# A change to a kernel

A Trainium2 kernel in Tile. Each change is traced through the code before it is run; then its result is given, and at the end why.

## The inputs

From the reference program:

~~~python
kernel_name = 'mk_gnn_preln_d1_gnn_r8_ce48a6'
_drawn_inputs = setup_inputs
def setup_inputs(seed: int=0):
    np.random.seed(seed)
    _w = jnp.asarray
    def _rec_inputs():
        import jax
        import jax.numpy as jnp
        _gk = jax.random.key(seed)
        x = -0.000202 + 1 * jax.random.normal(jax.random.fold_in(_gk, 1), (12500, 128), jnp.float32)
        src = jax.random.randint(jax.random.fold_in(_gk, 2), (400000,), 0, 12500, jnp.int32)
        dst = jax.random.randint(jax.random.fold_in(_gk, 3), (400000,), 0, 12500, jnp.int32)
        _o = jnp.argsort(dst, stable=True)
        src = src[_o]
        dst = dst[_o]
        edge_attr_32 = 0.000196303 + 1.00016 * jax.random.normal(jax.random.fold_in(_gk, 11), (400000, 32), jnp.float32)
        return (x, src, dst, edge_attr_32)
    x, src, dst, edge_attr_32 = _rec_inputs()
    def _L0_gnn_setup():
        import jax, jax.numpy as jnp
        import numpy as np
        N, E = (6250, 100000)
        ND, ED, OD = (128, 32, 128)
        key = jax.random.key(seed)
        ks = jax.random.split(key, 12)
        inp = {'x': jax.random.normal(ks[0], (N, ND), dtype=jnp.float32), 'ei': jax.random.randint(ks[1], (2, E), 0, N, dtype=jnp.int64), 'ea': jax.random.normal(ks[2], (E, ED), dtype=jnp.float32), 'w1': jax.random.normal(ks[3], (2 * ND + ED, OD), dtype=jnp.float32) / np.sqrt(2 * ND + ED), 'b1': jnp.zeros((OD,), dtype=jnp.float32), 'w2': jax.random.normal(ks[4], (OD, OD), dtype=jnp.float32) / np.sqrt(OD), 'b2': jnp.zeros((OD,), dtype=jnp.float32), 'w_ih': jax.random.normal(ks[5], (OD, 3 * ND), dtype=jnp.float32) / np.sqrt(OD), 'b_ih': jnp.zeros((3 * ND,), dtype=jnp.float32), 'w_hh': jax.random.normal(ks[6], (ND, 3 * ND), dtype=jnp.float32) / np.sqrt(ND), 'b_hh': jnp.zeros((3 * ND,), dtype=jnp.float32)}
        return inp
    _L0_gnn_all = _L0_gnn_setup()
    _L0_gnn_in = {k: v for k, v in _L0_gnn_all.items() if k in ('w1', 'b1', 'w2', 'b2', 'w_ih', 'b_ih', 'w_hh', 'b_hh')}
    del _L0_gnn_all
    return {'x': x, 'src': src, 'dst': dst, 'edge_attr_32': edge_attr_32, 'L0_gnn_w1': _L0_gnn_in['w1'], 'L0_gnn_b1': _L0_gnn_in['b1'], 'L0_gnn_w2': _L0_gnn_in['w2'], 'L0_gnn_b2': _L0_gnn_in['b2'], 'L0_gnn_w_ih': _L0_gnn_in['w_ih'], 'L0_gnn_b_ih': _L0_gnn_in['b_ih'], 'L0_gnn_w_hh': _L0_gnn_in['w_hh'], 'L0_gnn_b_hh': _L0_gnn_in['b_hh']}
def setup_inputs(seed=0):
    import zlib
    import numpy as np
    out = dict(_drawn_inputs(seed))
    spreads = {'L0_gnn_b1': (0.0, 0.1),
     'L0_gnn_b2': (0.0, 0.1),
     'L0_gnn_b_ih': (0.0, 0.766),
     'L0_gnn_b_hh': (0.0, 0.8)}
    factors = {}
    for name, (base, spread) in spreads.items():
        noise = np.random.default_rng([zlib.crc32(name.encode()), seed]).standard_normal(out[name].shape)
        drawn = base * np.exp(spread * noise) if base else spread * noise
        out[name] = jnp.asarray(drawn.astype(out[name].dtype))
    for name, factor in factors.items():
        out[name] = (out[name] * factor).astype(out[name].dtype)
    return out
~~~

## The kernel

This version passes the check below.

~~~python
from contextlib import ExitStack
import concourse.bass as bass
import concourse.tile as tile
from concourse import mybir
from concourse._compat import with_exitstack
from concourse.masks import make_identity
F32 = mybir.dt.float32
F16 = mybir.dt.float16
I32 = mybir.dt.int32
U8 = mybir.dt.uint8
BF16 = mybir.dt.bfloat16
ET = mybir.EngineType
AF = mybir.ActivationFunctionType
ALU = mybir.AluOpType
AX = mybir.AxisListType
N, E, D, DE = 12500, 400000, 128, 32
T = E // 128
SUP = 20
GRP = 4
GPS = SUP // GRP
SUP0 = T % SUP
NS = T // SUP + 1
W = 128 - DE
V = 36
LAST = N - W
NT = -(-N // 128)
NFULL = N // 128
BAT = (4,) + (8,) * 11 + (NFULL - 92, 1)
RAW = 20
GBUFS = 19
EARLY = 11
PLACE = 8
LOAD = 32
STEP = {"act": 4, "dve": 4, "sp": 2}
SPREAD = {"act": 30, "dve": 46, "sp": 12}
NR = 12672
H_AT = 16512
SCALE = 16.0
ROW = 512
FREE, HOLD = -1, -2
@with_exitstack
def tile_gnn(ctx: ExitStack, tc: tile.TileContext, x, src, srcT, dstT, eaT, w1, b1, w2T, b2,
             wih, bih, whh, bhh, out):
    nc = tc.nc
    ctx.enter_context(tc.manual_schedule())
    const = ctx.enter_context(tc.tile_pool(name="const", bufs=1))
    hT_all = const.tile([128, N], F32, name="hT_all")
    h_bytes = hT_all.bitcast(U8)
    gp = ctx.enter_context(tc.tile_pool(name="gp", bufs=GBUFS))
    p2 = ctx.enter_context(tc.tile_pool(name="p2", bufs=2))
    p4 = ctx.enter_context(tc.tile_pool(name="p4", bufs=8))
    p3i = ctx.enter_context(tc.tile_pool(name="p3i", bufs=3))
    early = ExitStack()
    ge = early.enter_context(tc.tile_pool(name="ge", bufs=EARLY, side="right"))
    ps2 = ctx.enter_context(tc.tile_pool(name="ps2", bufs=2, space=bass.MemoryType.PSUM))
    ps1 = ctx.enter_context(tc.tile_pool(name="ps1", bufs=1, space=bass.MemoryType.PSUM))
    dram = ctx.enter_context(tc.tile_pool(name="dram", bufs=1, space=bass.MemoryType.DRAM))
    groups = []
    def tiles(k):
        return (0 if k == 0 else SUP0 + (k - 1) * SUP, SUP0 + k * SUP)
    for k in range(NS):
        t, end = tiles(k)
        while t < end:
            n = min(GRP, end - t)
            groups.append((k, t, n))
            t += n
    NG = len(groups)
    first = {}
    last = {}
    for g, (k, t, n) in enumerate(groups):
        first.setdefault(k, g)
        last[k] = g
    JOBS0 = 2 * EARLY + GBUFS
    BEGIN = {"act": JOBS0, "dve": JOBS0, "sp": JOBS0}
    mode, order = {}, {}
    for m, n in SPREAD.items():
        order[m] = []
    for m, n in SPREAD.items():
        lo = BEGIN[m] + 30
        for i in range(n):
            g = lo + int((i + 0.5) * (NG - 4 - lo) / n)
            while g in mode:
                g += 1
            mode[g] = m
            order[m].append(g)
    CH = PLACE * SUP
    src_i = {}
    def indices(c):
        if c * CH < T:
            n = min(CH, T - c * CH)
            src_i[c] = p3i.tile([128, CH], I32, name="src_i")
            nc.sync.dma_start(src_i[c][:, :n], srcT[:, c * CH:c * CH + n])
    indices(0)
    NPL = -(-NS // PLACE)
    dst_i = {}
    def dst_tile(c):
        if c >= NPL:
            return
        t0, t1 = tiles(c * PLACE)[0], tiles(min(NS, (c + 1) * PLACE) - 1)[1]
        dst_i[c] = p3i.tile([128, PLACE * SUP], I32, name="dst_i", bufs=2)
        nc.sync.dma_start(dst_i[c][:, :t1 - t0], dstT[:, t0:t1])
    ident = const.tile([128, 128], F32, name="ident")
    make_identity(nc, ident)
    ident_bf = const.tile([128, 128], BF16, name="ident_bf")
    nc.vector.tensor_copy(ident_bf, ident)
    unscale = const.tile([128, 128], F16, name="unscale")
    nc.vector.tensor_scalar(unscale, ident, 1.0 / SCALE, None, op0=ALU.mult)
    iota = const.tile([128, V], F16, name="iota")
    nc.gpsimd.iota(iota, pattern=[[1, V]], base=0, channel_multiplier=0,
                   allow_small_or_imprecise_dtypes=True)
    A = dram.tile([N, 2 * D], F16, name="A")
    stats = [dram.tile([NT * 128, 1], F32, name=f"stats{i}") for i in range(2)]
    S = dram.tile([NR, D + 1], F32, name="S")
    G = {}
    def early_group(g):
        return g < EARLY or EARLY + GBUFS <= g < 2 * EARLY + GBUFS
    taker, rings = {}, {True: [], False: []}
    for g in range(NG):
        if g not in mode:
            ring = rings[early_group(g)]
            size = EARLY if early_group(g) else GBUFS
            taker[g] = ring[-size] if len(ring) >= size else -1
            ring.append(g)
    def gather(g):
        if g >= NG:
            return
        if g in mode:
            return
        k, t0, n = groups[g]
        pool = ge if early_group(g) else gp
        G[g] = pool.tile([128, GRP, D], F32, name="G")
        table = x if g < RAW else A
        rows = G[g] if g < RAW else G[g].bitcast(F16)
        for j in range(n):
            c, i = divmod(t0 + j, CH)
            nc.gpsimd.indirect_dma_start(
                out=rows[:, j, :], out_offset=None, in_=table,
                in_offset=bass.IndirectOffsetOnAxis(ap=src_i[c][:, i:i + 1], axis=0))
    for g in range(RAW):
        gather(g)
    def sub(k, j):
        shift = max(0, tiles(k)[0] * 128 * N // E - LAST)
        return min(max(j * GRP * 128 * N // E - 8 + shift, 0), W - V)
    offs = const.tile([128, 2, SUP], F32, name="offs")
    OHB = [[const.tile([128, GRP, W], F32, name=f"OH{j}_{i}") for i in range(2)]
           for j in range(GPS)]
    for j in range(GPS):
        for i, k in enumerate((1, NS - 1)):
            nc.vector.memset(offs[:, i, j * GRP:(j + 1) * GRP], float(sub(k, j)))
            nc.vector.memset(OHB[j][i], 0.0)
    w1a = const.tile([128, D], F32, name="w1a")
    nc.scalar.dma_start(w1a, w1[0:128, :])
    eps = const.tile([128, 1], F32, name="eps")
    nc.vector.memset(eps, 1e-5)
    ones = const.tile([1, 128], F32, name="ones")
    nc.vector.memset(ones, 1.0)
    brow = const.tile([33, 512], F32, name="brow")
    nc.vector.memset(brow, 0.0)
    TOT = [const.tile([128, 2 * W], F32, name=f"TOT{i}") for i in range(2)]
    DEG = [const.tile([33, 2 * W], F32, name=f"DEG{i}") for i in range(2)]
    for i in range(2):
        nc.vector.memset(TOT[i], 0.0)
        nc.vector.memset(DEG[i], 0.0)
        nc.vector.memset(DEG[i][32:33, :W], 1.0)
    def bn(pool, xs, P, n):
        b = pool.tile([128, SUP, 6], F32, name="bn")
        mv = pool.tile([128, SUP, 2], F32, name="mv")
        for j in range(n):
            nc.vector.bn_stats(b[:P, j, :], xs(j))
        for j in range(n):
            nc.vector.bn_aggr(mv[:P, j, :], b[:P, j, :])
        return mv
    def bn_sqrt(pool, mv, P, n):
        s = pool.tile([128, SUP], F32, name="s")
        nc.scalar.activation(s[:P, :n], mv[:P, :n, 1], AF.Sqrt, bias=eps[:P, :])
        return mv, s
    def bn_fin(pool, st, mvs, P, n):
        mv, s = mvs
        y = pool.tile([128, SUP], F32, name="y")
        nc.vector.reciprocal(y[:P, :n], s[:P, :n])
        v = pool.tile([128, SUP], F32, name="v")
        nc.vector.tensor_scalar(v[:P, :n], mv[:P, :n, 1], 1e-5, -0.5, op0=ALU.add, op1=ALU.mult)
        nc.vector.tensor_tensor(v[:P, :n], v[:P, :n], y[:P, :n], op=ALU.mult)
        nc.vector.tensor_tensor(v[:P, :n], v[:P, :n], y[:P, :n], op=ALU.mult)
        nc.vector.scalar_tensor_tensor(st[:P, :n, 0], v[:P, :n], 1.5, y[:P, :n],
                                       op0=ALU.add, op1=ALU.mult)
        nc.vector.scalar_tensor_tensor(st[:P, :n, 1], mv[:P, :n, 0], -1.0, st[:P, :n, 0],
                                       op0=ALU.mult, op1=ALU.mult)
    def relu_norm(o, xi, st):
        nc.scalar.activation(o, xi, AF.Relu, bias=st[:, 1:2], scale=st[:, 0:1])
    st_all = const.tile([128, NT, 2], F32, name="st_all")
    nc.vector.memset(st_all[:, NFULL, :], 0.0)
    with tc.tile_pool(name="pp", bufs=3) as pp:
        bats = [(sum(BAT[:b]), n) for b, n in enumerate(BAT)]
        xs = {}
        def PB(b):
            return 128 if bats[b][0] < NFULL else N - NFULL * 128
        def nodes(t, i0, n, P):
            return t[i0 * 128:i0 * 128 + n * P, :].rearrange("(i p) f -> p i f", p=P)
        def load(b):
            if b < len(bats):
                i0, n = bats[b]
                P = PB(b)
                xs[b] = pp.tile([128, 8, D], F32, name="xs", bufs=5)
                nc.sync.dma_start(xs[b][:P, :n, :], nodes(x, i0, n, P))
        mvs, asb = {}, {}
        def stat(b):
            if b < len(bats):
                i0, n = bats[b]
                mvs[b] = bn(pp, lambda j: xs[b][:PB(b), j, :], PB(b), n)
        def sqr(b):
            if b < len(bats):
                mvs[b] = bn_sqrt(pp, mvs[b], PB(b), bats[b][1])
        def fin(b):
            if b < len(bats):
                i0, n = bats[b]
                bn_fin(pp, st_all[:, i0:i0 + n, :], mvs.pop(b), PB(b), n)
        for b in range(5):
            load(b)
        w1b = const.tile([128, D], F32, name="w1b")
        nc.sync.dma_start(w1b, w1[128:256, :])
        wih_s = const.tile([128, 3 * D], F32, name="wih_s")
        nc.sync.dma_start(wih_s, wih)
        whh_s = const.tile([128, 3 * D], F32, name="whh_s")
        nc.sync.dma_start(whh_s, whh)
        w2T_s = const.tile([128, D], F32, name="w2T_s")
        nc.sync.dma_start(w2T_s, w2T)
        b2_s = const.tile([128, 1], F32, name="b2_s")
        nc.sync.dma_start(b2_s, b2.rearrange("(f o) -> f o", o=1))
        rows = const.tile([1, 6 * D + D], F32, name="rows")
        nc.sync.dma_start(rows[:, 0:384], bih.rearrange("(o f) -> o f", o=1))
        nc.sync.dma_start(rows[:, 384:768], bhh.rearrange("(o f) -> o f", o=1))
        nc.sync.dma_start(rows[:, 768:896], b1.rearrange("(o f) -> o f", o=1))
        RW = []
        for i in range(3):
            r = const.tile([128, D], F32, name=f"RW{i}")
            nc.sync.dma_start(r[W:128, :], w1[256:288, :])
            RW.append(r)
        indices(1)
        base_d = const.tile([1, NS - 1], I32, name="base_d")
        nc.sync.dma_start(base_d, dstT[0:1, SUP0::SUP])
        dst_tile(0)
        stat(0)
        sqr(0)
        fin(0)
        stat(1)
        sqr(1)
        chunks = [(b, c) for b, (i0, n) in enumerate(bats) for c in range(0, n, 4)]
        def chunk(q):
            b, c = chunks[q]
            i0, n = bats[b]
            return b, i0, c, min(n, c + 4), PB(b), (i0 + c) * 128
        pts, pas = {}, {}
        NC = len(chunks)
        for q in range(NC + 3):
            if q < NC:
                b, i0, c, e, P, n0 = chunk(q)
                if c == 0:
                    stat(b + 2)
                    fin(b + 1)
            if 1 <= q <= NC:
                b, i0, c, e, P, n0 = chunk(q - 1)
                pts[q - 1] = ps2.tile([128, 512], F32, name="oh")
                for j in range(c, e):
                    nc.tensor.transpose(pts[q - 1][:, (j - c) * P:(j - c + 1) * P],
                                        xs[b][:P, j, :], ident[:P, :P])
                if e == bats[b][1]:
                    load(b + 5)
            if q >= 3:
                b, i0, c, e, P, n0 = chunk(q - 3)
                if c == 0:
                    asb[b] = pp.tile([128, 8, 2 * D], F16, name="asb", bufs=2)
                hi, lo = asb[b][:P, c:e, :D], asb[b][:P, c:e, D:]
                pa = pas.pop(q - 3)[:P, :e - c, :]
                nc.scalar.activation(hi, pa, AF.Copy, scale=SCALE)
            if q < NC:
                b, i0, c, e, P, n0 = chunk(q)
                for j in range(c, e):
                    relu_norm(xs[b][:P, j, :], xs[b][:P, j, :], st_all[:P, i0 + j, :])
                if e == bats[b][1]:
                    sqr(b + 2)
            if 1 <= q <= NC:
                b, i0, c, e, P, n0 = chunk(q - 1)
                copy = nc.scalar.copy if q % 4 == 0 else nc.vector.tensor_copy
                copy(hT_all[:, n0:n0 + (e - c) * P], pts.pop(q - 1)[:, :(e - c) * P])
            if q >= 3:
                b, i0, c, e, P, n0 = chunk(q - 3)
                nc.vector.scalar_tensor_tensor(lo, pa, SCALE, hi, op0=ALU.mult,
                                               op1=ALU.subtract)
                if e == bats[b][1]:
                    nc.sync.dma_start(nodes(A, i0, e, P), asb[b][:P, :e, :])
            if 2 <= q <= NC + 1:
                b, i0, c, e, P, n0 = chunk(q - 2)
                pas[q - 2] = ps2.tile([128, GRP, D], F32, name="pre")
                for j in range(c, e):
                    nc.tensor.matmul(pas[q - 2][:P, j - c, :],
                                     hT_all[:, n0 + (j - c) * P:n0 + (j - c + 1) * P], w1a,
                                     start=True, stop=True)
        pt = ps2.tile([128, 512], F32, name="oh")
        stT = pp.tile([NT, 2, 128], F32, name="stT", bufs=1)
        for i in range(2):
            nc.tensor.transpose(pt[:NT, i * 128:(i + 1) * 128], st_all[:, :, i], ident)
        nc.vector.tensor_copy(stT.rearrange("i c p -> i (c p)"), pt[:NT, :256])
        for i in range(2):
            nc.sync.dma_start(stats[i].rearrange("(i p) o -> i (p o)", p=128), stT[:, i, :])
    p3 = ctx.enter_context(tc.tile_pool(name="p3", bufs=3, reuse_waits="tile"))
    base_f = const.tile([1, NS], F32, name="base_f")
    nc.vector.tensor_copy(base_f[:, 1:], base_d)
    nc.vector.memset(base_f[:, 0:1], 0.0)
    nc.vector.tensor_scalar(base_f, base_f, float(LAST), 0.0, op0=ALU.min, op1=ALU.max)
    base_i = const.tile([1, NS], I32, name="base_i")
    nc.vector.tensor_copy(base_i, base_f)
    base_b = const.tile([128, NS], F32, name="base_b")
    pm = ps1.tile([128, 512], F32, name="misc")
    nc.tensor.matmul(pm[:, :NS], ones, base_f, start=True, stop=True)
    nc.vector.tensor_copy(base_b, pm[:, :NS])
    dloc = const.tile([128, T], F16, name="dloc")
    lim = const.tile([128, 2, NPL], F32, name="lim")
    def place(c):
        if c >= NPL:
            return
        k0, k1 = c * PLACE, min(NS, (c + 1) * PLACE)
        t0, t1 = tiles(k0)[0], tiles(k1 - 1)[1]
        df = p2.tile([128, PLACE * SUP], F32, name="dst_f")
        nc.vector.tensor_copy(df[:, :t1 - t0], dst_i.pop(c)[:, :t1 - t0])
        if k0 == 0:
            nc.vector.tensor_copy(dloc[:, :SUP0], df[:, :SUP0])
        kb = max(k0, 1)
        tb = tiles(kb)[0]
        nc.vector.tensor_tensor(
            dloc[:, tb:t1].rearrange("p (k t) -> p k t", t=SUP),
            df[:, tb - t0:t1 - t0].rearrange("p (k t) -> p k t", t=SUP),
            base_b[:, kb:k1, None].to_broadcast([128, k1 - kb, SUP]), op=ALU.subtract)
        if k0 == 0:
            nc.vector.tensor_tensor(dloc[:, :SUP0], dloc[:, :SUP0], offs[:, 0, :SUP0],
                                    op=ALU.subtract)
        ke = min(k1, NS - 1)
        te = tb + (ke - kb) * SUP
        v = dloc[:, tb:te].rearrange("p (k t) -> p k t", t=SUP)
        nc.vector.tensor_tensor(v, v, offs[:, 0:1, :].to_broadcast([128, ke - kb, SUP]),
                                op=ALU.subtract)
        if ke < k1:
            nc.vector.tensor_tensor(dloc[:, te:t1], dloc[:, te:t1], offs[:, 1, :],
                                    op=ALU.subtract)
        nc.vector.tensor_reduce(lim[:, 0, c:c + 1], dloc[:, t0:t1], AX.X, ALU.max)
        nc.vector.tensor_reduce(lim[:, 1, c:c + 1], dloc[:, t0:t1], AX.X, ALU.min)
    place(0)
    dst_tile(1)
    b1b = const.tile([128, D], F32, name="b1b")
    pm = ps1.tile([128, 512], F32, name="nd")
    nc.tensor.matmul(pm[:, :D], ones, rows[:, 768:896], start=True, stop=True)
    nc.vector.tensor_copy(b1b, pm[:, :D])
    w2ih = const.tile([128, 3 * D], F32, name="w2ih")
    delta_r = const.tile([1, NS - 1], F32, name="delta_r")
    delta_c = const.tile([1, NS - 1], F32, name="delta_c")
    delta_i = const.tile([1, NS - 1], I32, name="delta_i")
    def node_setup():
        nc.vector.tensor_tensor(delta_r, base_f[:, 1:], base_f[:, :-1], op=ALU.subtract)
        nc.vector.tensor_scalar(delta_c, delta_r, float(W), 0.0, op0=ALU.min, op1=ALU.max)
        nc.vector.tensor_copy(delta_i, delta_c)
        pm = ps1.tile([128, 512], F32, name="nd")
        nc.tensor.matmul(pm[:, :384], w2T_s, wih_s, start=True, stop=True)
        nc.vector.tensor_copy(w2ih, pm[:, :384])
        pm = ps1.tile([128, 512], F32, name="misc")
        nc.tensor.matmul(pm[0:1, :384], b2_s, wih_s, start=True, stop=True)
        nc.vector.tensor_copy(brow[0:1, :384], pm[0:1, :384])
        nc.vector.tensor_tensor(rows[:, 0:256], rows[:, 0:256], rows[:, 384:640], op=ALU.add)
        nc.vector.tensor_copy(brow[32:33, 0:384], rows[:, 0:384])
        nc.vector.tensor_copy(brow[32:33, 384:512], rows[:, 640:768])
    flag = const.tile([1, 1], I32, name="flag")
    def check_windows():
        m = const.tile([128, 2], F32, name="lim1")
        nc.vector.tensor_reduce(m[:, 0:1], lim[:, 0, :], AX.X, ALU.max)
        nc.vector.tensor_reduce(m[:, 1:2], lim[:, 1, :], AX.X, ALU.min)
        bad = const.tile([128, 2], F32, name="bad")
        nc.vector.tensor_scalar(bad[:, 0:1], m[:, 0:1], float(V - 1), None, op0=ALU.is_gt)
        nc.vector.tensor_scalar(bad[:, 1:2], m[:, 1:2], 0.0, None, op0=ALU.is_lt)
        one = const.tile([128, 1], F32, name="one")
        nc.vector.tensor_tensor(one, bad[:, 0:1], bad[:, 1:2], op=ALU.max)
        pm = ps1.tile([128, 512], F32, name="misc")
        nc.tensor.transpose(pm[0:1, :128], one, ident)
        f = const.tile([1, 4], F32, name="flags")
        nc.vector.tensor_reduce(f[:, 0:1], pm[0:1, :128], AX.X, ALU.max)
        nc.vector.tensor_tensor(delta_r, delta_r, delta_c, op=ALU.not_equal)
        nc.vector.tensor_reduce(f[:, 1:2], delta_r, AX.X, ALU.max)
        nc.vector.tensor_scalar(f[:, 2:3], base_f[:, NS - 1:NS], float(LAST), None,
                                op0=ALU.not_equal)
        nc.vector.tensor_reduce(f[:, 3:4], f[:, 0:3], AX.X, ALU.max)
        nc.vector.tensor_copy(flag, f[:, 3:4])
    Ls, xw, hT, regs, dcol, OH, RT, HE, SEG = ({} for _ in range(9))
    def fetch(k):
        if k >= NS:
            return
        t0, t1 = tiles(k)
        Ls[k] = p3.tile([128, SUP * 128], F32, name="L", bufs=2)
        nc.sync.dma_start(Ls[k][W:128, :(t1 - t0) * 128], eaT[:, t0 * 128:t1 * 128])
    def fetch_window(k):
        if k >= NS:
            return
        b = nc.sync.value_load(base_i[0:1, k:k + 1], min_val=0, max_val=LAST)
        regs[k] = b
        xw[k] = p4.tile([W, D], F32, name="xw")
        nc.sync.dma_start(xw[k], x[bass.ds(b, W), :])
        dcol[k] = p4.tile([W, GPS], F32, name="dcol")
    def window(k):
        if k >= NS:
            return
        b = nc.scalar.value_load(base_i[0:1, k:k + 1], min_val=0, max_val=LAST)
        hT[k] = p4.tile([128, W], F32, name="hT")
        nc.scalar.copy(hT[k], hT_all[:, bass.ds(b, W)])
        yield
        pm = ps1.tile([128, 512], F32, name="misc")
        nc.tensor.matmul(pm[:W, :D], hT[k], w1b, start=True, stop=True)
        yield
        nc.vector.tensor_tensor(RW[k % 3][:W, :], pm[:W, :D], b1b[:W, :], op=ALU.add)
    def onehot(g):
        if g >= NG:
            return
        k, t0, n = groups[g]
        j = g - first[k]
        o = sub(k, j)
        if o != sub(1, j):
            nc.vector.memset(OHB[j][k % 2], 0.0)
        OH[g] = OHB[j][k % 2]
        nc.vector.tensor_tensor(
            OH[g][:, :n, o:o + V], dloc[:, t0:t0 + n, None].to_broadcast([128, n, V]),
            iota[:, None, :].to_broadcast([128, n, V]), op=ALU.is_equal)
    def raw_h(g):
        if g < RAW:
            for j in range(groups[g][2]):
                relu_norm(G[g][:, j, :], G[g][:, j, :], HE[g][:, j, :])
    def raw_stats(g):
        if g < RAW:
            n = groups[g][2]
            HE[g] = bn_sqrt(p2, bn(p2, lambda j: G[g][:, j, :], 128, n), 128, n)
    def raw_fin(g):
        if g < RAW:
            n = groups[g][2]
            st = p2.tile([128, GRP, 2], F32, name="st_raw", bufs=4)
            bn_fin(p2, st[:, :n, :], HE[g], 128, n)
            HE[g] = st
    PT, PP = {}, {}
    def flip(g):
        if g >= NG:
            return
        k, t0, n = groups[g]
        PT[g] = ps2.tile([128, 512], F32, name="oh")
        for j in range(n):
            nc.tensor.transpose(PT[g].bitcast(BF16)[:W, j * 128:(j + 1) * 128],
                                OH[g].bitcast(BF16)[:, j, 1::2], ident_bf)
    def unflip(g):
        if g >= NG:
            return
        k, t0, n = groups[g]
        c0 = (t0 - tiles(k)[0]) * 128
        nc.scalar.activation(Ls[k][:W, c0:c0 + n * 128], PT.pop(g).bitcast(BF16)[:W, :n * 128], AF.Copy,
                             accum_out=dcol[k][:, g - first[k]:g - first[k] + 1])
        if g < RAW:
            pt = ps1.tile([128, 512], F32, name="misc")
            for j in range(n):
                nc.tensor.transpose(pt[:, j * 128:(j + 1) * 128], G[g][:, j, :], ident)
            hT = p3.tile([128, 512], F32, name="hTe", bufs=2)
            nc.vector.tensor_copy(hT[:, :n * 128], pt[:, :n * 128])
            HE[g] = hT
    def pre(g):
        if g >= NG:
            return
        k, t0, n = groups[g]
        c0 = (t0 - tiles(k)[0]) * 128
        PP[g] = ps2.tile([128, GRP, D], F32, name="pre")
        rows = g not in HE
        if rows:
            parts = G.pop(g).bitcast(F16)
            for i in range(2):
                nc.tensor.matmul(PP[g][:, :n, :], unscale, parts[:, :n, i * D:(i + 1) * D],
                                 start=i == 0, stop=False)
        for j in range(n):
            nc.tensor.matmul(PP[g][:, j, :], Ls[k][:, c0 + j * 128:c0 + (j + 1) * 128],
                             RW[k % 3], start=not rows, stop=rows and j == n - 1)
            if not rows:
                nc.tensor.matmul(PP[g][:, j, :], HE[g][:, j * 128:(j + 1) * 128], w1a,
                                 start=False, stop=True)
    def relu(g):
        if g >= NG:
            return
        n = groups[g][2]
        RT[g] = p3.tile([128, GRP, D], F32, name="R", bufs=3)
        nc.scalar.activation(RT[g][:, :n, :], PP.pop(g)[:, :n, :], AF.Relu)
        G.pop(g, None)
        HE.pop(g, None)
    def seg(g):
        k, t0, n = groups[g]
        if g == first[k]:
            SEG[k] = ps2.tile([128, 512], F32, name="seg")
        for j in range(n):
            o = 0 if g == first[k] and j == 0 else sub(k, g - first[k])
            e = W if g == first[k] and j == 0 else o + V
            nc.tensor.matmul(SEG[k][:, o:e], RT[g][:, j, :], OH[g][:, j, o:e],
                             start=(g == first[k] and j == 0), stop=(g == last[k] and j == n - 1))
        RT.pop(g)
        OH.pop(g)
    def carry(k, pm):
        cur, prv = TOT[k % 2], TOT[(k + 1) % 2]
        dcur, dprv = DEG[k % 2], DEG[(k + 1) % 2]
        if k == 0:
            nc.vector.tensor_copy(cur[:, :W], SEG[k][:, :W])
            nc.vector.tensor_copy(dcur[0:1, :W], pm[0:1, :W])
        else:
            d = nc.vector.value_load(delta_i[0:1, k - 1:k], min_val=0, max_val=W)
            nc.vector.tensor_tensor(cur[:, :W], SEG[k][:, :W], prv[:, bass.ds(d, W)], op=ALU.add)
            nc.vector.tensor_tensor(dcur[0:1, :W], pm[0:1, :W], dprv[0:1, bass.ds(d, W)],
                                    op=ALU.add)
    def gates_mm(pn, S, dg, hT):
        nc.tensor.matmul(pn[:W, :], dg, brow, start=True, stop=False)
        yield
        nc.tensor.matmul(pn[:W, 0:256], hT, whh_s[:, 0:256], start=False, stop=False)
        nc.tensor.matmul(pn[:W, 384:512], hT, whh_s[:, 256:384], start=False, stop=False)
        yield
        nc.tensor.matmul(pn[:W, 0:384], S, w2ih, start=False, stop=True)
    def gates(pn, xi, hT=None, h=None):
        rz = p2.tile([W, 256], F32, name="rz")
        nc.scalar.activation(rz, pn[:W, 0:256], AF.Sigmoid)
        yield 3
        t = p2.tile([W, D], F32, name="t")
        nc.vector.tensor_tensor(t, rz[:, 0:128], pn[:W, 384:512], op=ALU.mult)
        yield 1
        nc.vector.tensor_tensor(t, t, pn[:W, 256:384], op=ALU.add)
        yield 2
        if h is None:
            h = pn[:W, 256:384]
            nc.tensor.transpose(h, hT, ident)
        nn = p2.tile([W, D], F32, name="nn")
        nc.scalar.activation(nn, t, AF.Tanh)
        yield 2
        d = p2.tile([W, D], F32, name="d")
        nc.vector.tensor_tensor(d, h, nn, op=ALU.subtract)
        yield FREE
        o = p2.tile([W, D], F32, name="o")
        nc.vector.tensor_tensor(o, xi, nn, op=ALU.add)
        yield 1
        nc.vector.tensor_tensor(d, d, rz[:, 128:256], op=ALU.mult)
        yield 1
        nc.vector.tensor_tensor(o, o, d, op=ALU.add)
        yield o
    def node(k):
        ng = last[k] - first[k] + 1
        ds1 = p2.tile([W, 1], F32, name="ds1")
        nc.vector.tensor_reduce(ds1, dcol[k][:, :ng], AX.X, ALU.add)
        yield 1
        pn = ps1.tile([128, 512], F32, name="nd")
        nc.tensor.matmul(pn[0:1, :W], ds1, ident[:W, :W], start=True, stop=True)
        yield 2
        carry(k, pn)
        yield 2
        yield HOLD
        pn = ps1.tile([128, 512], F32, name="nd")
        for _ in gates_mm(pn, TOT[k % 2][:, :W], DEG[k % 2][:, :W], hT[k]):
            yield 1
        yield 2
        for o in gates(pn, xw[k], hT=hT[k]):
            yield o if isinstance(o, int) else 0
        yield 8
        nc.sync.dma_start(out[bass.ds(regs[k], W), :], o)
    pj = []
    late = ExitStack()
    by_hand = [g for m in ("sp", "act", "dve") for g in order[m]]
    NJ = len(by_hand)
    NSP = len(order["sp"])
    place_of = const.tile([NJ, 2], F32, name="place_of")
    for i, (to_sp, to_others) in enumerate(((ROW, 4), (0, H_AT))):
        nc.vector.memset(place_of[:, i:i + 1], float(to_others))
        nc.vector.memset(place_of[:NSP, i:i + 1], float(to_sp))
    A_bytes = A.bitcast(U8).rearrange("n f -> (n f)")
    at = const.tile([NJ, GRP * 128], I32, name="at")
    def job_indices(r):
        t0 = groups[by_hand[r]][1]
        nc.sync.dma_start(at[r:r + 1, :], src[t0 * 128:(t0 + GRP) * 128].rearrange(
            "(o e) -> o e", o=1))
    def one_by_one(m, g):
        k, t0, n = groups[g]
        et = {"act": ET.Activation, "dve": ET.DVE, "sp": ET.SP}[m]
        r = by_hand.index(g)
        if m == "sp":
            G[g] = pj[0].tile([128, GRP, D], F32, name="G_sp")
            rows = G[g].bitcast(U8)
        else:
            HE[g] = pj[0].tile([128, GRP * 128], F32, name=f"HE_{m}")
            he = HE[g].bitcast(U8)
        for e0 in range(0, n * 128, LOAD):
            low, high = (0, ROW * (N - 1)) if m == "sp" else (H_AT, H_AT + 4 * (N - 1))
            _, vals = nc.values_load_multi_w_load_instructions(
                at[r:r + 1, e0:e0 + LOAD], engines=[et], min_val=low, max_val=high,
                skip_runtime_bounds_check_because="src holds numbers of nodes")
            for i, v in enumerate(vals):
                e = e0 + i
                if m == "act":
                    nc.scalar.copy(he[:, e * 4:e * 4 + 4], h_bytes[:, bass.ds(v - H_AT, 4)])
                elif m == "dve":
                    nc.vector.tensor_reduce(he[:, e * 4:e * 4 + 4],
                                            h_bytes[:, bass.ds(v - H_AT, 4), None],
                                            AX.X, ALU.max)
                else:
                    nc.sync.dma_start(rows[e % 128:e % 128 + 1, e // 128, :],
                                      A_bytes[bass.ds(v, ROW)].rearrange("(o f) -> o f", o=1))
                if i % STEP[m] == STEP[m] - 1:
                    yield
    jobs = {}
    for m, gl in order.items():
        start = BEGIN[m]
        for g in gl:
            end = g - (8 if m == "sp" else 4)
            jobs.setdefault(start, []).append((m, g, end - start))
            start = end
    live = {}
    PH = 4
    def run_jobs(g, phase):
        if g == JOBS0 and phase == 0:
            early.close()
            pj.append(late.enter_context(tc.tile_pool(name="pj", bufs=2, side="right")))
        if phase == 0:
            for m, q, span in jobs.get(g, ()):
                steps = groups[q][2] * 128 // STEP[m]
                live[m] = [one_by_one(m, q), g, span, steps, 0]
        for m, job in list(live.items()):
            it, start, span, steps, done = job
            want = -(-steps * ((g - start) * PH + phase + 1) // (span * PH))
            while job[4] < want:
                job[4] += 1
                if next(it, "end") == "end":
                    del live[m]
                    break
    asked = [RAW]
    def gathers(g):
        while asked[0] < NG and (asked[0] in mode or taker[asked[0]] < g + 2):
            gather(asked[0])
            asked[0] += 1
    def run(it):
        for _ in it:
            pass
    gathers(0)
    fetch_window(0)
    fetch(0)
    fetch_window(1)
    fetch(1)
    fetch_window(2)
    run(window(0))
    run(window(1))
    for g in range(6):
        if g < 5:
            onehot(g)
        raw_stats(g)
        if g >= 1:
            raw_fin(g - 1)
            raw_h(g - 1)
        if 4 <= g:
            pre(g - 4)
        if 1 <= g < 5:
            flip(g - 1)
        if 2 <= g < 5:
            unflip(g - 2)
    relu(0)
    nodes_left = []
    windows_left = []
    def step_nodes(g):
        late_by = len(nodes_left) - 2
        ahead = 0
        for q in list(nodes_left):
            it, wait, free = q
            if wait == HOLD:
                wait = HOLD if g < RAW - 6 or ahead else 0
            elif wait > 1 and late_by <= 0:
                wait -= 1
            else:
                wait = next(it, None)
                if wait is None:
                    nodes_left.remove(q)
                elif wait == FREE:
                    q[2], wait = True, 0
            q[1] = wait
            if not q[2]:
                ahead += 1
                if wait != HOLD or ahead == 2:
                    break
    for g in range(NG):
        k, t0, n = groups[g]
        j = g - first[k]
        gathers(g)
        if j == 0:
            if k == 1:
                fetch(2)
            fetch_window(k + 3)
            if k:
                windows_left.append(window(k + 1))
                nodes_left.append([node(k - 1), 0, False])
        if j == 3:
            fetch(k + 2)
        if j == 0 and k % PLACE == 1:
            indices(k // PLACE + 2)
        if j == 0 and k % PLACE == 3:
            place(k // PLACE + 1)
            dst_tile(k // PLACE + 2)
        if g == NG - 40:
            check_windows()
        for r in range(3 * g, min(3 * g + 3, NJ)):
            job_indices(r)
        if g == JOBS0 - 2:
            nc.vector.tensor_scalar(at, at, place_of[:, 0:1], place_of[:, 1:2],
                                    op0=ALU.mult, op1=ALU.add)
        def step(left):
            if next(left[0], "end") == "end":
                left.pop(0)
        def other(phase):
            run_jobs(g, phase)
            if windows_left and phase % 2 == 0:
                step(windows_left)
            for _ in range(max(1, 2 * len(nodes_left) - 3)):
                step_nodes(g)
        other(0)
        raw_fin(g + 5)
        raw_stats(g + 6)
        onehot(g + 5)
        flip(g + 4)
        raw_h(g + 5)
        other(1)
        unflip(g + 3)
        pre(g + 2)
        other(2)
        relu(g + 1)
        seg(g)
        if g == 0:
            node_setup()
        other(3)
    nodes_left.append([node(NS - 1), 0, False])
    for it, _, _ in nodes_left:
        run(it)
    late.close()
    fb = ctx.enter_context(tc.tile_pool(name="fb", bufs=1, side="right"))
    def general_setup():
        z = fb.tile([128, 11 * (D + 1)], F32, name="z")
        nc.vector.memset(z, 0.0)
        Sv = S.rearrange("(p r) f -> p (r f)", p=128)
        for i in range(9):
            nc.sync.dma_start(Sv[:, i * 11 * (D + 1):(i + 1) * 11 * (D + 1)], z)
        low = fb.tile([128, 128], F32, name="low")
        nc.gpsimd.iota(low, pattern=[[-1, 128]], base=0, channel_multiplier=1,
                       allow_small_or_imprecise_dtypes=True)
        nc.vector.tensor_scalar(low, low, 0.0, None, op0=ALU.is_gt)
        spare = fb.tile([128, 1], F32, name="spare")
        nc.gpsimd.iota(spare, pattern=[[1, 1]], base=N, channel_multiplier=1,
                       allow_small_or_imprecise_dtypes=True)
        return low, spare
    def rows_of(o, table, idx):
        nc.gpsimd.indirect_dma_start(
            out=o, out_offset=None, in_=table,
            in_offset=bass.IndirectOffsetOnAxis(ap=idx[:, 0:1], axis=0))
    def general_edges(i, low, spare):
        isrc = fb.tile([128, 1], I32, name="isrc")
        nc.sync.dma_start(isrc, srcT[:, bass.ds(i, 1)])
        idst = fb.tile([128, 1], I32, name="idst")
        nc.sync.dma_start(idst, dstT[:, bass.ds(i, 1)])
        ea = fb.tile([128, 128], F32, name="ea")
        nc.sync.dma_start(ea[W:128, :], eaT[:, bass.ds(i * 128, 128)])
        parts = fb.tile([128, 2 * D], F16, name="parts")
        rows_of(parts, A, isrc)
        xd = fb.tile([128, D], F32, name="xd")
        rows_of(xd, x, idst)
        sd = [fb.tile([128, 1], F32, name=f"sd{i}") for i in range(2)]
        for i in range(2):
            rows_of(sd[i], stats[i], idst)
        nc.scalar.activation(xd, xd, AF.Relu, bias=sd[1], scale=sd[0])
        pm = ps1.tile([128, 512], F32, name="misc")
        nc.tensor.transpose(pm[:, :D], xd, ident)
        hT = fb.tile([128, D], F32, name="hT")
        nc.vector.tensor_copy(hT, pm[:, :D])
        pn = ps1.tile([128, 512], F32, name="nd")
        nc.tensor.matmul(pn[:, :D], hT, w1b, start=True, stop=False)
        nc.tensor.matmul(pn[:, :D], ea[W:128, :], RW[0][W:128, :], start=False, stop=True)
        R = fb.tile([128, D + 1], F32, name="R1")
        ag = fb.tile([128, D], F32, name="ag")
        nc.vector.tensor_tensor(ag, parts[:, :D], parts[:, D:], op=ALU.add)
        nc.vector.scalar_tensor_tensor(ag, ag, 1.0 / SCALE, b1b, op0=ALU.mult, op1=ALU.add)
        nc.vector.tensor_tensor(ag, ag, pn[:, :D], op=ALU.add)
        nc.scalar.activation(R[:, :D], ag, AF.Relu)
        nc.vector.memset(R[:, D:D + 1], 1.0)
        df = fb.tile([128, 1], F32, name="df")
        nc.vector.tensor_copy(df, idst)
        dw = fb.tile([128, 128], F32, name="dw")
        nc.vector.tensor_copy(dw, df.to_broadcast([128, 128]))
        pm = ps1.tile([128, 512], F32, name="misc")
        nc.tensor.transpose(pm[:, :128], dw, ident)
        M = fb.tile([128, 128], F32, name="M")
        nc.vector.tensor_tensor(M, pm[:, :128], dw, op=ALU.is_equal)
        pn = ps1.tile([128, 512], F32, name="nd")
        nc.tensor.matmul(pn[:, :D + 1], M, R, start=True, stop=True)
        nc.vector.tensor_tensor(M, M, low, op=ALU.mult)
        cnt = fb.tile([128, 1], F32, name="cnt")
        nc.vector.tensor_reduce(cnt, M, AX.X, ALU.max)
        mv = fb.tile([128, 1], F32, name="mv1")
        nc.vector.tensor_tensor(mv, spare, df, op=ALU.subtract)
        nc.vector.tensor_tensor(mv, mv, cnt, op=ALU.mult)
        nc.vector.tensor_tensor(mv, mv, df, op=ALU.add)
        ito = fb.tile([128, 1], I32, name="ito")
        nc.vector.tensor_copy(ito, mv)
        sg = fb.tile([128, D + 1], F32, name="sg")
        rows_of(sg, S, idst)
        nc.vector.tensor_tensor(sg, sg, pn[:, :D + 1], op=ALU.add)
        nc.gpsimd.indirect_dma_start(
            out=S, out_offset=bass.IndirectOffsetOnAxis(ap=ito[:, 0:1], axis=0),
            in_=sg, in_offset=None)
    def general_nodes(sl):
        xn = fb.tile([W, D], F32, name="xn")
        nc.sync.dma_start(xn, x[sl, :])
        sn = fb.tile([W, 2], F32, name="sn")
        for i in range(2):
            nc.sync.dma_start(sn[:, i:i + 1], stats[i][sl, :])
        Sn = fb.tile([W, D + 1], F32, name="Sn")
        nc.sync.dma_start(Sn, S[sl, :])
        h = fb.tile([W, D], F32, name="hn")
        relu_norm(h, xn, sn)
        pm = ps1.tile([128, 512], F32, name="misc")
        nc.tensor.transpose(pm[:, 0:W], h, ident[:W, :W])
        nc.tensor.transpose(pm[:, 128:128 + W], Sn[:, :D], ident[:W, :W])
        nc.tensor.transpose(pm[0:1, 256:256 + W], Sn[:, D:D + 1], ident[:W, :W])
        hT = fb.tile([128, W], F32, name="hnT")
        nc.vector.tensor_copy(hT, pm[:, 0:W])
        ST = fb.tile([128, W], F32, name="SnT")
        nc.vector.tensor_copy(ST, pm[:, 128:128 + W])
        nc.vector.tensor_copy(DEG[0][0:1, :W], pm[0:1, 256:256 + W])
        pn = ps1.tile([128, 512], F32, name="nd")
        for _ in gates_mm(pn, ST, DEG[0][:, :W], hT):
            pass
        for o in gates(pn, xn, h=h):
            pass
        nc.sync.dma_start(out[sl, :], o)
    f = nc.values_load(flag[0:1, 0:1], min_val=0, max_val=1)
    with tc.If(f == 1):
        consts = general_setup()
        with tc.For_i(0, T, 1) as i:
            general_edges(i, *consts)
        with tc.For_i(0, N // W, 1) as i:
            general_nodes(bass.ds(i * W, W))
        general_nodes(slice(LAST, N))
_OUTS = [((12500, 128), 'float32')]
def kernel(**inputs):
    import numpy as _np
    import concourse.bacc as _bacc
    import concourse.tile as _tile
    from concourse import mybir as _mybir
    from concourse.bass_utils import run_bass_kernel_spmd as _run
    a = {k: _np.asarray(v) for k, v in inputs.items()}
    ins = {
        "x": a["x"],
        "src": a["src"],
        "srcT": a["src"].reshape(T, 128).T,
        "dstT": a["dst"].reshape(T, 128).T,
        "eaT": a["edge_attr_32"].T,
        "w1": a["L0_gnn_w1"],
        "b1": a["L0_gnn_b1"],
        "w2T": a["L0_gnn_w2"].T,
        "b2": a["L0_gnn_b2"],
        "wih": a["L0_gnn_w_ih"],
        "bih": a["L0_gnn_b_ih"],
        "whh": a["L0_gnn_w_hh"],
        "bhh": a["L0_gnn_b_hh"],
    }
    nc = _bacc.Bacc("TRN2", target_bir_lowering=False, num_devices=1)
    arrays, args = {}, []
    for name, v in ins.items():
        v = _np.ascontiguousarray(v)
        arrays[f"in_{name}"] = v
        args.append(nc.dram_tensor(f"in_{name}", v.shape, _mybir.dt.from_np(v.dtype),
                                   kind="ExternalInput").ap())
    for i, (shape, dtype) in enumerate(_OUTS):
        dt = _mybir.dt.from_np(_np.dtype(dtype))
        args.append(nc.dram_tensor(f"out_{i}", shape, dt, kind="ExternalOutput").ap())
    with _tile.TileContext(nc) as tc:
        tile_gnn(tc, *args)
    r = _run(nc, [arrays], core_ids=[0])
    return r.results[0]["out_0"]
~~~

## The check

Each version is built for the chip and then run in the instruction-level simulator with its race detector on. The run must end, and the outputs must be finite and agree with the reference within bounds. A version can fail by a data race, a semaphore race, a deadlock, NaN or inf, wrong values, a read of memory that it has not written, or a refusal by the build. The simulator fills memory that was never written with NaN and refuses most reads of bytes that still belong to an earlier tile. Tile gives a tile its slot at its first write; tiles of one tag take their slots in the order in which the code first writes them, while other ready work may be reordered; a deadlock over slots is found when the kernel is built.

## Change 1, to the kernel above

~~~diff
--- before.py
+++ after.py
@@ -8,6 +8,7 @@
 F16 = mybir.dt.float16
 I32 = mybir.dt.int32
 U8 = mybir.dt.uint8
+U16 = mybir.dt.uint16
 BF16 = mybir.dt.bfloat16
 ET = mybir.EngineType
 AF = mybir.ActivationFunctionType
@@ -32,9 +33,10 @@
 PLACE = 8
 LOAD = 32
 STEP = {"act": 4, "dve": 4, "sp": 2}
-SPREAD = {"act": 30, "dve": 46, "sp": 12}
+SPREAD = {"act": 41, "dve": 67, "sp": 13}
 NR = 12672
-H_AT = 16512
+RING = 8192
+H_AT = RING + 128
 SCALE = 16.0
 ROW = 512
 FREE, HOLD = -1, -2
@@ -566,12 +568,9 @@
     by_hand = [g for m in ("sp", "act", "dve") for g in order[m]]
     NJ = len(by_hand)
     NSP = len(order["sp"])
-    place_of = const.tile([NJ, 2], F32, name="place_of")
-    for i, (to_sp, to_others) in enumerate(((ROW, 4), (0, H_AT))):
-        nc.vector.memset(place_of[:, i:i + 1], float(to_others))
-        nc.vector.memset(place_of[:NSP, i:i + 1], float(to_sp))
     A_bytes = A.bitcast(U8).rearrange("n f -> (n f)")
     at = const.tile([NJ, GRP * 128], I32, name="at")
+    at16 = const.tile([NJ, GRP * 128], U16, name="at16")
     def job_indices(r):
         t0 = groups[by_hand[r]][1]
         nc.sync.dma_start(at[r:r + 1, :], src[t0 * 128:(t0 + GRP) * 128].rearrange(
@@ -589,7 +588,7 @@
         for e0 in range(0, n * 128, LOAD):
             low, high = (0, ROW * (N - 1)) if m == "sp" else (H_AT, H_AT + 4 * (N - 1))
             _, vals = nc.values_load_multi_w_load_instructions(
-                at[r:r + 1, e0:e0 + LOAD], engines=[et], min_val=low, max_val=high,
+                (at if m == "sp" else at16)[r:r + 1, e0:e0 + LOAD], engines=[et], min_val=low, max_val=high,
                 skip_runtime_bounds_check_because="src holds numbers of nodes")
             for i, v in enumerate(vals):
                 e = e0 + i
@@ -701,11 +700,11 @@
             dst_tile(k // PLACE + 2)
         if g == NG - 40:
             check_windows()
-        for r in range(3 * g, min(3 * g + 3, NJ)):
+        for r in range(4 * g, min(4 * g + 4, NJ)):
             job_indices(r)
         if g == JOBS0 - 2:
-            nc.vector.tensor_scalar(at, at, place_of[:, 0:1], place_of[:, 1:2],
-                                    op0=ALU.mult, op1=ALU.add)
+            nc.vector.tensor_scalar(at16, at, 4.0, float(H_AT), op0=ALU.mult, op1=ALU.add)
+            nc.vector.tensor_scalar(at[:NSP, :], at[:NSP, :], float(ROW), None, op0=ALU.mult)
         def step(left):
             if next(left[0], "end") == "end":
                 left.pop(0)
@@ -863,7 +862,8 @@
         "whh": a["L0_gnn_w_hh"],
         "bhh": a["L0_gnn_b_hh"],
     }
-    nc = _bacc.Bacc("TRN2", target_bir_lowering=False, num_devices=1)
+    nc = _bacc.Bacc("TRN2", target_bir_lowering=False, num_devices=1,
+                    dynamic_dma_scratch_size=RING)
     arrays, args = {}, []
     for name, v in ins.items():
         v = _np.ascontiguousarray(v)
~~~

### Trace

1. The hunks in order.
 - `U16` is added.
 - `SPREAD` goes from 30/46/12 to 41/67/13, which changes `mode`, `order`, `taker`, `jobs` and `NJ`.
 - `H_AT` becomes 8192+128 = 8320, with `RING = 8192`.
 - `place_of` goes. `at16`, [NJ, 512] U16, comes into `const`.
 - `one_by_one` loads from `at` for sp and from `at16` for act and dve.
 - `job_indices` runs four per group.
 - One `tensor_scalar` over `at` becomes two.
 - `Bacc` receives `dynamic_dma_scratch_size=RING`.

2. Shapes. NJ = 41+67+13 = 121, so `at` and `at16` use 121 partitions, within 128. `at16` costs 1024 bytes per partition and `at` keeps 2048. `place_of` had 8 bytes of payload. A smaller descriptor scratch frees space if the argument is the per-partition carveout, so no pressure on space appears.

3. Group numbers. T = 3125, SUP0 = 5, NS = 157. Block 0 gives groups of 4 and 1, and the other 156 give five groups of 4, so NG = 2+780 = 782. `lo` = 41+30 = 71 and the range is 782-4-71 = 707.
 - Act: spacing 17.24, first 71+8 = 79, last 71+698 = 769.
 - Dve: spacing 10.55, first 71+5 = 76, last 71+701 = 772.
 - Sp: spacing 54.4, first 71+27 = 98 before any bump, last about 750.
 - `while g in mode: g += 1` moves a few by one or two. All stay below 782, and all are groups of four tiles, so `src[t0 * 128:(t0 + GRP) * 128]` stays within src.

4. Is every row of `at` written before it is scaled? `range(4 * g, min(4 * g + 4, NJ))` gives rows 0..3 at g = 0, 60..63 at g = 15 and only row 120 at g = 30. Scaling stands at `g == JOBS0 - 2` = 39. Three per group would have ended at g = 40, so the four is needed and sufficient. Each DMA fills all 512 columns, and Tile's tracking makes the scaling wait for them.

5. The two scaling instructions. The first reads all of `at` and writes `at16` = 4·src + 8320. The largest value is 4·12499+8320 = 58316, below 65536, and exact in the VectorE's fp32. The second writes `at[:NSP, :]` times 512, at most 6,399,488, below 2^24 and so exact.
 Could the second overwrite rows that the first still reads? Both name the tile `at`, so the write-after-read is tracked, and both are in DVE code order. The second starts at partition 0. Immediates with `None` as the second scalar already appear for `unscale`.

6. Does each job read the right tile? `by_hand` lists sp first, so the 13 sp rows are 0..12 and `at[:NSP]` is exactly those. Act rows are 13..53 and dve rows 54..120, all read from `at16`, whose every row was written. The sp rows of `at16` hold unused values. The multiplied value reaches `A_bytes[bass.ds(v, ROW)]` with the same unit as before, since `place_of` gave ROW and 0 to those rows.

7. The loads are from a 2-byte tile into registers. A read of 32 U16 elements at `e0` a multiple of 32 starts at a multiple of 64 bytes, aligned to its element. Declared bounds are 8320 and 58316, matching the contents if the load zero-extends an unsigned element. Whether the register load accepts this dtype is settled in code not printed; the Trainium skill does not say. This is the largest unknown.

8. Does the address still hit h? Code takes `h_bytes[:, bass.ds(v - H_AT, 4)]`. With v = 4·src + H_AT the offset is 4·src whatever `hT_all`'s base turns out to be, because the same constant is added and subtracted. The last byte is 49996+4 = 50000, the end of the [128, 12500] F32 row. Thus a base different from 8320 would cost register arithmetic, not values.

9. The smaller ring. Each gather moves 128 rows, and the rings hold 16-byte descriptors. On a row-per-descriptor count spread over 16 engines, a gather needs about 8 per side per engine plus a completion. Even split in two, 8192 bytes hold 256 descriptors per side per partition, well above one gather. The skill's page on hangs warns of too many descriptors for the 16 KiB carveout on the Pool queue, and halving it moves toward that limit. No single DMA here is near it. The handling of many queued gathers is in unseen code.

10. Job schedule. The first dve job spans 41 to 72: 31 groups, 124 phases, 128 steps. A middle one spans about 10 groups, 40 phases, some 3.2 steps per phase. In the last phase `want` equals `steps`, so all 128 yields are taken and every instruction is emitted before `live[m]` is replaced. Sp has 256 steps in about 54 groups, also complete. The final dve job ends at 768, before `pre(772)` at g = 770.

11. Slots in `pj`, two per tag. Dve job q+1 starts at g_q-4 in the other slot. Job q+2 wants q's slot at g_{q+1}-4, at least about g_q+5, while `pre(g_q)` is issued at loop g_q-2. So the reader precedes the reuse in the code, and no cycle over slots forms. Act and sp have wider gaps. The pool opens at g = 41; the last `ge` group, 40, was read at g = 38.

12. The gather ring. With 121 of 707 groups removed, 19 `gp` slots reach about 23 to 25 groups ahead. In the main loop, `taker[...] < g + 2` admits only groups whose old holder's `pre` was already issued. `indices(c)` comes about 80 groups before its first use, so `src_i[c]` exists when a gather asks for it. Its three slots turn over each 40 groups, with older gathers issued before. Modes still begin past 71, outside RAW and the early groups.

13. Weighing. Ranges, rows, bounds and lifetimes all check out. The riskiest new access is the act and dve register load from `at16`; its contents are closed by `nc.vector.tensor_scalar(at16, at, 4.0, float(H_AT), ...)`, two groups before the first job. What remains is a possible build refusal over the U16 load or the scratch size, which no printed line supports. The forecast is a pass.

Verdict before the run: it passes the check (chance of passing: 81 in 100).

### Result

The version passed the check. It also gave the right result on a Trainium2 chip.

## Why change 1 passed

A near version read memory that it had not written, or went out of bounds:

~~~text
RuntimeError: Attempt to read data for sbuf tensor at_1318 (id: 176) accessed memory that's partially uninitialized
~~~

From that version to this one:

~~~diff
--- before.py
+++ after.py
@@ -701,5 +701,5 @@
         if g == NG - 40:
             check_windows()
-        for r in range(3 * g, min(3 * g + 3, NJ)):
+        for r in range(4 * g, min(4 * g + 4, NJ)):
             job_indices(r)
         if g == JOBS0 - 2:
~~~

The place most easily broken is the scaling at `g == JOBS0 - 2`. It reads all of `at`, so every row must be loaded by then. JOBS0 = 2·11 + 19 = 41, which makes that group 39. NJ = 41 + 67 + 13 = 121, so the rows are 0 to 120.

The line that keeps it right is `for r in range(4 * g, min(4 * g + 4, NJ)):`. It issues row 120 at g = 30, nine groups before `nc.vector.tensor_scalar(at16, at, 4.0, float(H_AT), op0=ALU.mult, op1=ALU.add)`.

The near version differs only in the 3. Its loop stands before the scaling in the same group, so by g = 39 it has issued rows 117 to 119 and none beyond. Row 120 would follow at g = 40, after the read. Its message names a tensor `at_1318` that is "partially uninitialized", which matches one unwritten row of 121. It names no instruction; the scaling into `at16` is likely the reader, since it is the first to read the whole tile.

The kernel before the change had 30 + 46 + 12 = 88 rows, finished at g = 29, and so was protected by its smaller job count. The rule, from the message, is that the simulator refuses most reads of unwritten bytes, this one of `at` among them.

The trace in hindsight. The forecast was right. Step 4 decided it: row 120 goes out at g = 30 with four per group, and at g = 40, too late, with three. One count is off: step 12 puts `indices(c)` about 80 groups before its first use, but gathers run ahead, so chunk 2, loaded at g = 2, is first asked for by `gather(80)` at g = 58, 56 groups later; the step's conclusion stands. Step 7 left the U16 register load open and step 9 left open the smaller ring under many queued gathers; both rested on code not printed, and step 9's split of the ring was a guess. The result settles them for this kernel and these inputs, in the build, the simulator and on the chip.

To carry over. When a change raises a job count whose rows are loaded a few per loop trip, recount the trip that loads the last row and compare it with the trip of the first instruction that reads the whole tile.
